# A change to a kernel

A Trainium2 kernel in raw Bass. Each change is traced through the code before it is run; then its result is given, and at the end why.

## The inputs

From the reference program:

~~~python
kernel_name = 'mk_conv_seq_d2_conv_nhwc512_r4_1bac5c'
~~~

The reference program's inputs, by name, type and shape:

~~~text
x: float32 [4, 16, 16, 128]
L0_conv_ln_g: float32 [128]
L0_conv_ln_b: float32 [128]
L0_conv_wq: float32 [128, 128]
L0_conv_bq: float32 [128]
L0_conv_wv: float32 [128, 128]
L0_conv_bv: float32 [128]
L0_conv_dw_w: float32 [128, 1, 7, 7]
L0_conv_dw_b: float32 [128]
L0_conv_pw_w: float32 [2, 128, 1, 1]
L0_conv_mq_w: float32 [128, 128]
L0_conv_mq_b: float32 [128]
L0_conv_mk_w: float32 [128, 128]
L0_conv_mk_b: float32 [128]
L0_conv_mv_w: float32 [128, 128]
L0_conv_mv_b: float32 [128]
L0_conv_mo_w: float32 [128, 128]
L0_conv_mo_b: float32 [128]
L0_conv_mlp_w: float32 [128, 128]
L0_conv_mlp_b: float32 [128]
L1_conv_gn_gamma: float32 [128]
L1_conv_gn_beta: float32 [128]
L1_conv_wq: float32 [128, 128]
L1_conv_bq: float32 [128]
L1_conv_wk: float32 [128, 128]
L1_conv_bk: float32 [128]
L1_conv_wv: float32 [128, 128]
L1_conv_bv: float32 [128]
L1_conv_wo: float32 [128, 128]
L1_conv_bo: float32 [128]
~~~

## The kernel

This version passes the check below. Parts that the changes do not touch are left out, as marked.

~~~python
from contextlib import ExitStack
import concourse.bass as bass
from concourse import mybir
from concourse.alu_op_type import AluOpType as ALU
F32 = mybir.dt.float32
BF16 = mybir.dt.bfloat16
ACT = mybir.ActivationFunctionType
AX = mybir.AxisListType
P = 128
B, H, W, C = 4, 16, 16, 128
HW = H * W
S = HW // P
T = B * S
NH = 8
HD = C // NH
G = 2
PAIRS = NH // 2
KS, R = 7, 2
OH, OW = H // R, W // R
PIX = OH * OW
VW = 2 * HD + 2
LN_EPS, GN_EPS = 1e-5, 1e-6
# ... lines 23 to 32 left out
SHIFTS = sorted(((sy, sx) for sy in SHIFT_1D for sx in SHIFT_1D), key=lambda s: s != (0, 0))
# ... lines 34 to 50 left out
def build(nc, x, early, fold, mid, late, rows, ln_rows, out):
    ctx = ExitStack()
    with ctx:
        def sb(name, shape, dt=F32):
            return ctx.enter_context(nc.sbuf_tensor(name, shape, dt))
# ... lines 56 to 59 left out
        bank = [bank0] + [score[:, j] for j in range(PAIRS)] + [ctx.enter_context(nc.psum_tensor(f"bank{i}", [P, 512], F32)) for i in range(5, 8)]
# ... lines 61 to 65 left out
        ones_row = sb("ones_row", [1, P])
        ones_col = sb("ones_col", [P, 1])
        warm = sb("warm", [P, P], BF16)
        eps = sb("eps", [P, 1])
        scratch = sb("scratch", [P, 4])
        neg_half = sb("neg_half", [P, B])
        def w(name):
            for n, (at, _) in PLACE.items():
                if name in at:
                    return packs[n][:, at[name][0]:at[name][1]]
            raise KeyError(name)
        def r(name):
            i = ROWS.index(name)
            return row[:, i * C:(i + 1) * C]
# ... lines 80 to 87 left out
        colsum = sb("colsum", [1, C])
        q_bias = sb("q_bias", [P, HW])
        m_q = sb("m_q", [P, C])
# ... lines 91 to 97 stand in the diff
        mlp_wg = sb("mlp_wg", [P, C])
        msa_bias = sb("msa_bias", [P, C])
        out_bias = sb("out_bias", [P, C])
# ... lines 101 to 114 left out
        sampled = sb("sampled", [P, B, PIX])
        k_t = sb("k_t", [P, B, PIX])
# ... lines 117 to 119 left out
        s_sub = sb("s_sub", [P, 2, NH, PIX])
# ... lines 121 to 123 left out
        att_t = sb("att_t", [P, 2, P])
        z = sb("z", [P, T, C])
        zst = sb("zst", [P, T, 6])
# ... lines 127 to 137 stand in the diff
        gmean = sb("gmean", [P, B])
        dev2 = sb("dev2", [P, B])
        gve = sb("gve", [P, B])
        grs = sb("grs", [P, B])
        x_gn = sb("x_gn", [P, B, HW])
        q1 = sb("q1", [P, B, HW])
        k1 = sb("k1", [P, B, HW])
        v1 = sb("v1", [P, B, S, C + 1])
        nmax1 = sb("nmax1", [P, T])
        p1 = sb("p1", [P, 2, S, HW])
        p1_t = sb("p1_t", [P, 2, S, S, P])
        rec1 = sb("rec1", [P, T])
        y = sb("y", [P, T, C])
        stages = {
            "loads and constants": """x_in0 x_in1 x_in2 early_in fold_in mid_in late_in rows_in lnrow_in xst_in
# ... lines 153 to 164 stand in the diff
        }
        s = {n: sem(n) for group in stages.values() for n in group.split()}
        block = ctx.enter_context(nc.Block())
# ... lines 168 to 172 left out
        def conv_views(n, g, k):
# ... lines 174 to 177 left out
            dst = bank[5][k * BLK:(k + 1) * BLK, 0:G * PIX].rearrange("p (yb x) -> p yb x", x=OW)[:, G * y0:G * y1, x0:x1_]
# ... lines 179 to 181 left out
            return bank[5 + i % 3]
        ATT_T, MSA = slice(HW, HW + P), slice(HW + P, HW + 2 * P)
        def value_half(copy, eng, e, g, done):
# ... lines 185 to 190 stand in the diff
            at = HW if b == 1 else 0
            return bank[max(b - 1, 0)][:, at:at + HW]
        def probs_out(copy, eng, b, t):
            eng.wait_ge(s[f"p1t{t}_mm"], b + 1)
            if b >= 2:
                eng.wait_ge(s["av1_mm"], 2 * (b - 2) + t + 1)
# ... lines 197 to 202 stand in the diff
        def _(sp):
            for b in range(G):
                sp.dma_start(x_hw[:, S * b:S * b + S, :], x_hw_dram[:, b]).then_inc(s[f"x_in{b}"], 16)
            sp.dma_start(packs["early"][:, :], early).then_inc(s["early_in"], 16)
            sp.dma_start(row[:, :], rows).then_inc(s["rows_in"], 16)
            sp.dma_start(x_hw[:, halves(1), :].rearrange("p (b s) c -> p b s c", s=S), x_hw_dram[:, G:B]).then_inc(s["x_in2"], 16)
# ... lines 209 to 212 left out
            sp.dma_start(packs["late"][:, :], late).then_inc(s["late_in"], 16)
# ... lines 214 to 216 left out
            for i in (T - 2, T - 1):
                sp.wait_ge(s["y_ok"], i + 1)
                t = i % S
                sp.dma_start(out_dram[:, B - 1, t * C:(t + 1) * C], y[:, i, :]).then_inc(s["y_out"], 16)
            sp.wait_ge(s["y_out"], 16 * (B + 1))
        @block.gpsimd
        def _(pool):
# ... lines 224 to 237 left out
            def norm_affine(h):
# ... lines 239 to 241 left out
                pool.tensor_tensor(x_g[:, t], x_hat[:, t], gb[:, 0:C].unsqueeze(1).to_broadcast([P, 4, C]), ALU.mult).then_inc(s["xg_ok"], 1)
                pool.wait_ge(s["xg_ok"], h + 1)
                pool.tensor_tensor(x_ln[:, t], x_g[:, t], gb[:, C:2 * C].unsqueeze(1).to_broadcast([P, 4, C]), ALU.add).then_inc(s["xln_ok"], 1)
            norm_affine(0)
            pool.wait_ge(s["mid_in"], 16)
            pool.tensor_copy(v_blk[:, :, :, 2 * HD:VW],
                             w("ones_mask").unsqueeze(1).unsqueeze(1).to_broadcast([P, B, PAIRS, 2])).then_inc(s["vones_set"], 1)
            norm_affine(1)
            pool.wait_ge(s["bilin_ok"], G)
            pool.wait_ge(s["msabias_ok"], 1)
            pool.wait_ge(s["xst_in"], 16)
            pool.tensor_tensor(x_res[:, :, :], x_st[:, :, :].rearrange("p b (s c) -> p (b s) c", s=S),
                               msa_bias[:, :].unsqueeze(1).to_broadcast([P, T, C]), ALU.add).then_inc(s["xres_ok"], 1)
            pool.wait_ge(s["k_ok"], 1)
            pool.tensor_tensor(k_blk[:, :, G:B].rearrange("p e b q -> p e (b q)"), k_t[:, G:B].rearrange("p b q -> p (b q)").unsqueeze(1).to_broadcast([P, 2, G * PIX]),
                               w("head_of").unsqueeze(2).to_broadcast([P, 2, G * PIX]), ALU.mult).then_inc(s["kblk_p"], 1)
            pool.wait_ge(s["late_in"], 16)
            pool.tensor_scalar(mlp_wg[:, :], w("mlp_w"), w("ln_g"), None, ALU.mult).then_inc(s["mlpw_ok"], 1)
# ... lines 260 to 270 stand in the diff
                pool.tensor_tensor(grs[:, i], gve[:, i], neg_half[:, i], ALU.pow).then_inc(s["grs_ok"], 1)
# ... lines 272 to 287 stand in the diff
            act.wait_ge(s["consts"], 1)
            act.activation(scratch[:, 0:1], eps[:, :], ACT.Sqrt)
            act.wait_ge(s["aggr"], 4)
            act.activation(sd[:, halves(0)], mv[:, halves(0), 1], ACT.Sqrt, bias=eps[:, 0:1]).then_inc(s["sdev"], 1)
            act.wait_ge(s["qbias_mm"], 1)
            act.copy(q_bias[:, :].rearrange("c (r s n) -> c r s n", r=2, s=S),
                     bank[5][:, 0:C].rearrange("c (r n) -> c r n", r=2).unsqueeze(2).to_broadcast([P, 2, S, C // 2])).then_inc(s["qbias_ok"], 1)
            act.wait_ge(s["aggr"], 8)
            act.activation(sd[:, halves(1)], mv[:, halves(1), 1], ACT.Sqrt, bias=eps[:, 0:1]).then_inc(s["sdev"], 1)
            act.wait_ge(s["shift_ok"], 1)
            for i in range(4, T):
                act.activation(x_hat[:, i], x_hw[:, i], ACT.Identity, scale=rstd[:, i:i + 1],
                               bias=shift[:, i - 4:i - 3]).then_inc(s["hat_a"], 1)
            def phases_out(g):
                act.wait_ge(s["move_a"], g + 1)
                act.copy(q_ph[:, g, 0:2].rearrange("p k n -> p (k n)"), bank[3][:, 0:2 * G * PIX]).then_inc(s["qph_a"], 1)
            def gelu_half(g):
                act.wait_ge(s["conv_mm"], g + 1)
                act.activation(o_act[:, 2 * g:2 * g + 2].rearrange("c b y x -> c y b x"),
                               bank[5][:, 0:G * PIX].rearrange("c (y b x) -> c y b x", b=G, x=OW), ACT.Gelu, bias=w("dw_b")).then_inc(s["gelu_ok"], 1)
# ... lines 308 to 310 left out
            def hats_half(g):
# ... lines 312 to 314 left out
                act.activation(hat_y[:, g].rearrange("p s q -> p (s q)"), abs_y[:, g], ACT.Relu, scale=-1.0, bias=1.0).then_inc(s["hy_ok"], 1)
# ... lines 316 to 320 left out
            act.copy(m_kv[:, :], bank[7][:, 0:2 * C]).then_inc(s["m_kv_ok"], 1)
            tanh_half(0)
            act.wait_ge(s["foldq_mm"], 1)
            act.copy(m_q[:, :], bank[6][:, 0:C]).then_inc(s["m_q_ok"], 1)
            hats_half(0)
            for j, name in enumerate(("mq_b", "mk_b", "mv_b")):
                act.activation(cols[:, j:j + 1], bank[6][:, C + j:C + j + 1], ACT.Identity,
                               bias=w(name)).then_inc(s["cols_ok"], 1)
            act.wait_ge(s["cols_ok"], 3)
            act.wait_ge(s["qh_mm"], 1)
            act.activation(qh[:, 0:512], bank[4][:, :], ACT.Identity, bias=cols[:, 0:1]).then_inc(s["qh_ok"], 1)
            value_half(act.copy, act, 1, 0, s["v_odd"])
            gelu_half(1)
            act.activation(scratch[:, 2:3], eps[:, :], ACT.Exp)
# ... lines 335 to 352 stand in the diff
                if i >= 2:
                    act.wait_ge(s["av_mm"], i - 1)
                act.activation(p_t[:, i % 2].rearrange("p j q -> p (j q)"), tile_bank(i)[:, :], ACT.Exp).then_inc(s["exp_ok"], 1)
            def att_tile(i):
                act.wait_ge(s["attt_mm"], i + 1)
# ... lines 358 to 392 stand in the diff
            gelu_image(3)
            def value_copy(b):
                act.wait_ge(s["v1_mm"], b + 1)
                act.copy(v1[:, b, :, 0:C], bank[1][:, 0:HW].rearrange("p (s c) -> p s c", s=S)).then_inc(s["v1_ok"], 1)
            def exp_image(b):
# ... lines 398 to 400 left out
                for t in range(S):
                    act.activation(p1[:, b % 2, t], bank[5 + b % 2][:, t * HW:(t + 1) * HW], ACT.Exp,
                                   bias=nmax1[:, 2 * b + t:2 * b + t + 1]).then_inc(s["p1_ok"], 1)
# ... lines 404 to 419 left out
        def _(dve):
# ... lines 421 to 457 left out
            scale = (H / R) / 2 * 0.5 * (W - 1)
            def rows_apart(g):
                dve.wait_ge(s["tanh_ok"], g + 1)
                dve.wait_ge(s["mid_in"], 16)
                dve.scalar_tensor_tensor(out=dist_y[:, g], in0=tanh[:, g, 1].unsqueeze(1).to_broadcast([P, S, G * PIX]), scalar=scale,
                                         in1=gy, op0=ALU.mult, op1=ALU.add).then_inc(s["dy_ok"], 1)
            def sample_weights(g):
                dve.scalar_tensor_tensor(out=dist_x[:, g], in0=tanh[:, g, 0], scalar=scale,
                                         in1=gx, op0=ALU.mult, op1=ALU.add).then_inc(s["dx_ok"], 1)
                dve.wait_ge(s["dx_ok"], g + 1)
                dve.tensor_scalar(falling_x[:, g], dist_x[:, g], -1.0, 1.0, ALU.mult, ALU.add).then_inc(s["fx_ok"], 1)
                dve.wait_ge(s["fx_ok"], g + 1)
                dve.scalar_tensor_tensor(out=hat_x[:, g], in0=dist_x[:, g], scalar=1.0,
                                         in1=falling_x[:, g], op0=ALU.add, op1=ALU.min).then_inc(s["hx_ok"], 1)
            def bilinear(g):
                dve.wait_ge(s["hx_ok"], g + 1)
                dve.wait_ge(s["hy_ok"], g + 1)
                dve.scalar_tensor_tensor(out=bilin[:, g], in0=hat_x[:, g].unsqueeze(1).to_broadcast([P, S, G * PIX]), scalar=0.0,
                                         in1=hat_y[:, g], op0=ALU.max, op1=ALU.mult).then_inc(s["bilin_ok"], 1)
            def sample_out(g):
                dve.wait_ge(s["interp_mm"], g + 1)
                dve.tensor_copy(sampled[:, 2 * g:2 * g + 2, :].rearrange("p b t -> p (b t)"), bank[0][:, 0:G * PIX]).then_inc(s["sampled_ok"], 1)
# ... lines 480 to 489 left out
            value_half(dve.tensor_copy, dve, 0, 0, s["v_even"])
            scores = score[:, :, 0:2 * PIX].rearrange("p j (e q) -> p j e q", q=PIX)
            def max_tile(i):
                dve.wait_ge(s["s_mm"], PAIRS * (i + 1))
                dve.tensor_reduce(smax[:, i % 2].rearrange("p (j e) -> p j e", e=2), scores, AX.X, ALU.max).then_inc(s["smax_ok"], 1)
            def shift_tile(i):
                dve.wait_ge(s["smax_ok"], i + 1)
                if i >= 2:
                    dve.wait_ge(s["pt_mm"], i - 1)
                dve.tensor_tensor(s_sub[:, i % 2].rearrange("p (j e) q -> p j e q", e=2), scores,
                                  smax[:, i % 2].rearrange("p (j e) -> p j e", e=2).unsqueeze(3).to_broadcast([P, PAIRS, 2, PIX]),
                                  ALU.subtract).then_inc(s["ssub_ok"], 1)
            def av(i):
                return tile_bank(i)[:, 0:PAIRS * VW].rearrange("p (j d) -> p j d", d=VW)
            def recip_tile(i):
                dve.wait_ge(s["av_mm"], i + 1)
                dve.reciprocal(recip[:, i % 2].rearrange("p (j e) -> p j e", e=2), av(i)[:, :, 2 * HD:VW]).then_inc(s["recip_ok"], 1)
            def norm_tile(i):
                dve.wait_ge(s["recip_ok"], i + 1)
                if i >= 2:
                    dve.wait_ge(s["attt_mm"], i - 1)
                dve.tensor_tensor(att[:, i % 2].rearrange("p (j e d) -> p j e d", j=PAIRS, e=2),
                                  av(i)[:, :, 0:2 * HD].rearrange("p j (e d) -> p j e d", e=2),
                                  recip[:, i % 2].rearrange("p (j e) -> p j e", e=2).unsqueeze(3).to_broadcast([P, PAIRS, 2, HD]),
                                  ALU.mult).then_inc(s["att_ok"], 1)
            def z_tile(i):
                dve.wait_ge(s["msa_mm"], i + 1)
                dve.wait_ge(s["xres_ok"], 1)
                dve.tensor_tensor(z[:, i], tile_bank(i)[:, MSA], x_res[:, i], ALU.add).then_inc(s["z_ok"], 1)
            def z_stats(i):
                dve.wait_ge(s["z_ok"], i + 1)
                dve.bn_stats(zst[:, i], z[:, i]).then_inc(s["zst_ok"], 1)
            def z_aggr(i):
                dve.wait_ge(s["zst_ok"], i + 1)
                dve.bn_aggr(zmv[:, i], zst[:, i]).then_inc(s["zmv_ok"], 1)
            def z_var(b):
                dve.wait_ge(s["zmv_ok"], 2 * b + 2)
                dve.tensor_scalar(zve[:, 2 * b:2 * b + 2], zmv[:, 2 * b:2 * b + 2, 1], LN_EPS, None, ALU.add).then_inc(s["zve_ok"], 1)
            def zhat_image(b):
# ... lines 529 to 567 stand in the diff
            def gn_aggr(b):
                dve.wait_ge(s["gst_ok"], b + 1)
                dve.bn_aggr(gmv[:, b], gst[:, b]).then_inc(s["gmv_ok"], 1)
            def gn_square(n):
                dve.wait_ge(s["dev_mm"], n + 1)
                for b in GN_SETS[n]:
                    dve.tensor_scalar(dev2[:, b:b + 1], bank[0][:, b:b + 1], bank[0][:, b:b + 1], None, ALU.mult).then_inc(s["dev2_ok"], 1)
# ... lines 575 to 582 stand in the diff
                dve.wait_ge(s["grs_ok"], n + 1)
                dve.tensor_scalar(x_gn[:, b], x1_t[:, b], gmean[:, b:b + 1], grs[:, b:b + 1],
# ... lines 585 to 591 stand in the diff
                t = slice(2 * b, 2 * b + 2)
                dve.wait_ge(s["s1_mm"], b + 1)
                dve.tensor_reduce(nmax1[:, t], bank[5 + b % 2][:, :].rearrange("p (t m) -> p t m", t=2), AX.X, ALU.max,
                                  negate=True).then_inc(s["nmax1_ok"], 1)
            def finish_tile(b, t):
                i = 2 * b + t
                dve.wait_ge(s["x1res_ok"], b + 1)
                dve.wait_ge(s["av1_mm"], i + 1 if b >= 2 else 2 * b + 2)
                dve.reciprocal(rec1[:, i:i + 1], av_bank(b, t)[:, t * HW + C:t * HW + C + 1]).then_inc(s["rec1_ok"], 1)
                dve.wait_ge(s["rec1_ok"], i + 1)
                dve.scalar_tensor_tensor(out=y[:, i], in0=av_bank(b, t)[:, t * HW:t * HW + C], scalar=rec1[:, i:i + 1], in1=x1_res[:, i],
                                         op0=ALU.mult, op1=ALU.add).then_inc(s["y_ok"], 1)
# ... lines 604 to 656 stand in the diff
            max_image(1)
            project_out(2)
            finish_image(0)
            max_image(2)
            project_out(3)
# ... lines 662 to 669 left out
        def _(pe):
            def mm(o, l, r_, start=True, stop=True, **k):
                return pe.matmul(o, l, r_, start=start, stop=stop, **k)
            def keep_warm(n, at=4):
                for _ in range(n):
                    mm(bank[at][:, :], warm[:, :], warm[:, :].unsqueeze(1).to_broadcast([P, 4, P]))
# ... lines 676 to 696 left out
            def conv_half(g, first, last):
# ... lines 698 to 739 left out
            def query_half(h):
# ... lines 741 to 744 left out
                mm(bank[(4, 7)[h]][:, :], m_q[:, :], x_ln[:, halves(h), :].rearrange("p t c -> p (t c)")).then_inc(s["qh_mm"], 1)
            def coord_half(g):
                pe.wait_ge(s["gelu_ok"], g + 1)
                if g == 1:
                    pe.wait_ge(s["v_even"], 1)
                    pe.wait_ge(s["v_odd"], 1)
                for d in range(2):
                    m = mm(bank[(1, 0)[g]][:, d * G * PIX:(d + 1) * G * PIX], w("pw")[:, 1 - d:2 - d].to_broadcast([P, P]),
                           o_act[:, 2 * g:2 * g + 2].rearrange("c b y x -> c (b y x)"))
                m.then_inc(s["coord_mm"], 1)
            def residual_bias():
# ... lines 756 to 770 stand in the diff
                    for t in range(S):
                        for e in range(2):
                            m = mm(bank[0][e * PIX:(e + 1) * PIX, b * PIX:(b + 1) * PIX], bilin[:, g, t, b * PIX:(b + 1) * PIX],
                                   x_hw[:, 2 * (G * g + b) + t].rearrange("p (t e) -> p t e", e=2)[:, :, e],
                                   start=(t == 0), stop=(t == S - 1))
                m.then_inc(s["interp_mm"], 1)
            def key_half(g):
# ... lines 778 to 785 stand in the diff
                               m_kv[:, C:2 * C].rearrange("p (j e d) -> p j e d", j=PAIRS, e=2)[:, :, e])
                m.then_inc(s["v_mm"], 1)
            def score_tile(i):
                b = i // S
                pe.wait_ge(s["kblk_ok" if b < G else "kblk_p"], 1)
                if i % 4 == 0:
                    pe.wait_ge(s["qh_ok"], i // 4 + 1)
                if i >= 1:
                    pe.wait_ge(s["ssub_ok"], i)
                for j in range(PAIRS):
                    h = slice(j * 2 * HD, (j + 1) * 2 * HD)
                    mm(bank[1 + j][:, 0:2 * PIX], qh[h, i * P:(i + 1) * P], k_blk[h, :, b],
                       tile_position=(j * 2 * HD, 0)).then_inc(s["s_mm"], 1)
            def transpose_scores(i):
                pe.wait_ge(s["ssub_ok"], i + 1)
# ... lines 801 to 809 stand in the diff
                    m = pe.transpose(tile_bank(i)[:, j * P:(j + 1) * P],
                                     s_sub[:, i % 2, 2 * j:2 * j + 2].rearrange("p h q -> p (h q)"), w("ident"))
                m.then_inc(s["pt_mm"], 1)
            def value_tile(i):
                b = i // S
                pe.wait_ge(s["exp_ok"], i + 1)
                pe.wait_ge(s["v_even"], b // G + 1)
                pe.wait_ge(s["v_odd"], b // G + 1)
                for j in range(PAIRS):
                    m = mm(tile_bank(i)[:, j * VW:(j + 1) * VW], p_t[:, i % 2, j], v_blk[:, b, j])
                m.then_inc(s["av_mm"], 1)
            def att_transpose(i):
                pe.wait_ge(s["att_ok"], i + 1)
                pe.transpose(tile_bank(i)[:, ATT_T], att[:, i % 2], w("ident")).then_inc(s["attt_mm"], 1)
            def out_project(i):
                pe.wait_ge(s["attt_ok"], i + 1)
                mm(tile_bank(i)[:, MSA], att_t[:, i % 2], w("mo_w")).then_inc(s["msa_mm"], 1)
            def z_transpose(b):
                pe.wait_ge(s["z_ok"], 2 * b + 2)
# ... lines 829 to 839 left out
                m.then_inc(s["zt_mm"], 1)
            def mlp_image(b):
                pe.wait_ge(s["zt_ok"], b + 1)
                pe.wait_ge(s["mlpw_ok"], 1)
                if b < 2:
                    pe.wait_ge(s["ssub_ok"], T)
                else:
                    pe.wait_ge(s["z_ok"], T - 3 + b)
                mm(bank[3 + b][:, 0:HW], mlp_wg[:, :], z_t[:, 2 * b:2 * b + 2, :].rearrange("c s q -> c (s q)")).then_inc(s["mlp_mm"], 1)
            N = len(SHIFTS)
            conv_half(0, 0, 6)
            move_half(1)
            conv_half(0, 6, N)
            fold_keys()
            coord_half(0)
            conv_half(1, 0, 5)
            query_half(0)
# ... lines 857 to 902 stand in the diff
                if b < 2:
                    pe.wait_ge(s["x1res_ok"], b + 1)
                else:
                    pe.wait_ge(s["k1_ok"], b - 1)
                mm(bank[3 + b % 2][:, 0:HW], wq1g[:, :], x_gn[:, b])
# ... lines 908 to 914 stand in the diff
                    m = mm(bank[1][:, t * C:(t + 1) * C], x_gn[:, b, t * P:(t + 1) * P], w_vog[:, :])
                m.then_inc(s["v1_mm"], 1)
            def score_image(b):
                pe.wait_ge(s["q1_ok"], b + 1)
                pe.wait_ge(s["k1_ok"], b + 1)
                if b < 2:
                    pe.wait_ge(s["x1res_ok"], b + 3)
                else:
                    pe.wait_ge(s["p1_ok"], 2 * (b - 1))
                for t in range(S):
                    m = mm(bank[5 + b % 2][:, t * HW:(t + 1) * HW], q1[:, b, t * P:(t + 1) * P], k1[:, b])
                m.then_inc(s["s1_mm"], 1)
            def transpose_tile(b, t):
                pe.wait_ge(s["p1_ok"], 2 * b + t + 1)
                if b >= 1:
                    pe.wait_ge(s[f"p1t{t}_ok"], b)
# ... lines 931 to 937 stand in the diff
            def transpose_image(b):
                for t in range(S):
                    transpose_tile(b, t)
            def value_rows(b, t):
                pe.wait_ge(s["v1_ok"], b + 1)
# ... lines 943 to 949 stand in the diff
                    pe.wait_ge(s["k1_ok"], 3 + t)
                elif b == 2:
                    pe.wait_ge(s["v1_ok"], B)
                for j in range(S):
                    m = mm(av_bank(b, t)[:, t * HW:t * HW + C + 1], p1_t[:, b % 2, t, j], v1[:, b, j], start=(j == 0), stop=(j == S - 1))
                m.then_inc(s["av1_mm"], 1)
# ... lines 956 to 996 stand in the diff
            score_image(1)
            transpose_image(0)
# ... lines 999 to 1069 left out
~~~

## The check

Each version is built for the chip and then run in the instruction-level simulator with its race detector on. The run must end, and the outputs must be finite and agree with the reference within bounds. A version can fail by a data race, a semaphore race, a deadlock, NaN or inf, wrong values, a read of memory that it has not written, or a refusal by the build. The simulator fills memory that was never written with NaN and refuses most reads of bytes that still belong to an earlier tile. The race detector takes semaphore waits and drains, with what follows from them, as order. Queue order serves between TensorE's matmuls and transposes, except in the row-tile case below; on another engine it does not order a compute instruction's write after an earlier compute instruction's read, whatever the distance. It also counts as data races, when nothing orders them, two engines on one PSUM bank and 32-partition quadrant, reads included; two matmuls from different row tiles of one tiling mode into one bank and quadrant; and two Pool instructions in which different Q7 cores both read or both write the same 16 partitions, the cores being counted from each operand's start partition. A wait on an engine's compute instruction covers its earlier compute instructions. Most reads of SBUF or PSUM bytes last written under another tensor's name are refused, padding included.

## Change 1, to the kernel above

~~~diff
--- before.py
+++ after.py
@@ -91,7 +91,8 @@
         m_kv = sb("m_kv", [P, 2 * C])
         w_vo = sb("w_vo", [P, C])
         cols = sb("cols", [P, 3])
-        cols1 = sb("cols1", [P, 3])
+        cols1 = sb("cols1", [P, 2])
+        mlp_col = sb("mlp_col", [P, 1])
         wq1g = sb("wq1g", [P, C])
         wk1g = sb("wk1g", [P, C])
         w_vog = sb("w_vog", [P, C])
@@ -127,11 +128,11 @@
         zmv = sb("zmv", [P, T, 2])
         zve = sb("zve", [P, T])
         zrs = sb("zrs", [P, T])
+        z_shift = sb("z_shift", [P, T])
         z_hat = sb("z_hat", [P, T, C])
         z_t = sb("z_t", [P, T, P])
         gel_t = sb("gel_t", [P, B, HW])
         x1_t = sb("x1_t", [P, B, HW])
-        z_res = sb("z_res", [P, T, C])
         x1_res = sb("x1_res", [P, T, C])
         gst = sb("gst", [P, B, 6])
         gmv = sb("gmv", [P, B, 2])
@@ -153,12 +154,12 @@
                 warm_set ones_set consts vones_set v1ones_set""",
             "norm of x": "stats aggr sdev rstd_ok shift_ok hat_ok hat_a xg_ok xln_ok",
             "folded weights": """colsum_mm colsum_ok qbias_mm qbias_ok foldq_mm m_q_ok cols_ok foldkv_mm m_kv_ok
-                fold1_mm w_vo_ok cols1_ok outbias_mm outbias_ok msabias_mm msabias_ok mlpw_ok gamma_ok""",
+                fold1_mm w_vo_ok cols1_ok outbias_mm outbias_ok msabias_mm msabias_ok mlpcol_ok mlpw_ok gamma_ok""",
             "convolution": """q_mm q_out wd_ok move_a move_v qph_a qph_v conv_mm gelu_ok""",
             "sampling": "coord_mm tanh_ok dx_ok dy_ok fx_ok ay_ok hx_ok hy_ok bilin_ok interp_mm sampled_ok",
             "queries, keys, values": "qh_mm qh_ok k_mm k_ok kblk_ok kblk_p v_mm v_even v_odd",
             "attention": """s_mm smax_ok ssub_ok pt_mm exp_ok av_mm recip_ok att_ok attt_mm attt_ok msa_mm xres_ok z_ok""",
-            "norm of z and MLP": "zst_ok zmv_ok zve_ok zrs_ok zhat_ok zt_mm zt_ok mlp_mm gel_ok zres_ok x1t_ok gelt_mm x1res_ok",
+            "norm of z and MLP": "zst_ok zmv_ok zve_ok zrs_ok zshift_ok zhat_ok zt_mm zt_ok mlp_mm gel_ok x1t_ok x1rows_mm x1res_ok",
             "group norm": "gst_ok gmv_ok dev_mm dev2_ok gvar_mm gve_ok gmean_ok grs_ok xgn_ok",
             "second attention": """qk_mm q1_ok k1_ok v1_mm v1_ok s1_mm nmax1_ok p1_ok p1t0_mm p1t1_mm p1t0_ok p1t1_ok
                 av1_mm rec1_ok y_ok y_out""",
@@ -185,6 +186,8 @@
             h = slice(e * PIX, (e + 1) * PIX)
             eng.wait_ge(s["v_mm"], g + 1)
             eng.wait_ge(s["vones_set"], 1)
+            if g == 1:
+                eng.wait_ge(s["k_ok"], 1)
             copy(v_blk[h, 2 * g:2 * g + 2, :, e * HD:(e + 1) * HD].rearrange("p b j d -> p (b j) d"),
                  bank[0][h, 0:G * PAIRS * HD].rearrange("p (n d) -> p n d", d=HD)).then_inc(done, 1)
         def query_image(b):
@@ -197,6 +200,8 @@
             copy(p1_t[:, b % 2, t].rearrange("p j q -> p (j q)"), bank[(2, 0)[t]][:, 0:HW]).then_inc(s[f"p1t{t}_ok"], 1)
         def av_bank(b, t):
             return bank[{(2, 1): 1, (3, 0): 3, (3, 1): 4}.get((b, t), 7)]
+        def gn_bank(n):
+            return bank[(1, 7)[n]]
         def zt_bank(b):
             return bank[2 if b % 2 == 0 else 7]
         @block.sync
@@ -260,11 +265,6 @@
             def z_scale(b):
                 pool.wait_ge(s["zve_ok"], b + 1)
                 pool.tensor_tensor(zrs[:, 2 * b:2 * b + 2], zve[:, 2 * b:2 * b + 2], neg_half[:, 0:2], ALU.pow).then_inc(s["zrs_ok"], 1)
-            def residual(b):
-                pool.wait_ge(s["z_ok"], 2 * b + 2)
-                pool.wait_ge(s["outbias_ok"], 1)
-                pool.tensor_tensor(z_res[:, 2 * b:2 * b + 2, :], z[:, 2 * b:2 * b + 2, :],
-                                   out_bias[:, :].unsqueeze(1).to_broadcast([P, S, C]), ALU.add).then_inc(s["zres_ok"], 1)
             def gn_pow(n):
                 i = slice(GN_SETS[n].start, GN_SETS[n].stop)
                 pool.wait_ge(s["gve_ok"], n + 1)
@@ -272,16 +272,12 @@
             z_scale(0)
             pool.tensor_scalar(wq1g[:, :], w("wq1"), w("gn_gamma"), None, ALU.mult)
             pool.tensor_scalar(wk1g[:, :], w("wk1"), w("gn_gamma"), None, ALU.mult)
+            z_scale(1)
+            z_scale(2)
             pool.wait_ge(s["w_vo_ok"], 1)
             pool.tensor_scalar(w_vog[:, :], w_vo[:, :], w("gn_gamma"), None, ALU.mult).then_inc(s["gamma_ok"], 1)
-            z_scale(1)
-            residual(0)
-            residual(1)
-            z_scale(2)
             z_scale(3)
             gn_pow(0)
-            residual(2)
-            residual(3)
             gn_pow(1)
         @block.scalar
         def _(act):
@@ -335,18 +331,19 @@
             tanh_half(1)
             act.wait_ge(s["msabias_mm"], 1)
             act.copy(msa_bias[:, :], bank[6][:, 0:C]).then_inc(s["msabias_ok"], 1)
+            act.activation(mlp_col[:, :], bank[6][:, C:C + 1], ACT.Identity, bias=w("mlp_b")).then_inc(s["mlpcol_ok"], 1)
             hats_half(1)
             def fold_out():
                 act.wait_ge(s["fold1_mm"], 1)
                 act.copy(w_vo[:, :], bank[0][:, 0:C]).then_inc(s["w_vo_ok"], 1)
-                for j, name in enumerate(("bq1", "bk1", "mlp_b")):
+                for j, name in enumerate(("bq1", "bk1")):
                     act.activation(cols1[:, j:j + 1], bank[0][:, C + j:C + j + 1], ACT.Identity, bias=w(name)).then_inc(s["cols1_ok"], 1)
             def query_out():
                 act.wait_ge(s["qh_mm"], 2)
                 act.activation(qh[:, 512:1024], bank[7][:, :], ACT.Identity, bias=cols[:, 0:1]).then_inc(s["qh_ok"], 1)
             def key_out():
-                act.wait_ge(s["k_mm"], 2)
-                act.activation(k_t[:, G:B, :].rearrange("c b q -> c (b q)"), bank[7][:, 0:G * PIX], ACT.Identity,
+                act.wait_ge(s["v_mm"], 2)
+                act.activation(k_t[:, G:B, :].rearrange("c b q -> c (b q)"), bank[0][:, G * PIX:2 * G * PIX], ACT.Identity,
                                bias=cols[:, 1:2]).then_inc(s["k_ok"], 1)
             def exp_tile(i):
                 act.wait_ge(s["pt_mm"], i + 1)
@@ -358,35 +355,47 @@
                 if i >= 2:
                     act.wait_ge(s["msa_mm"], i - 1)
                 act.copy(att_t[:, i % 2], tile_bank(i)[:, ATT_T]).then_inc(s["attt_ok"], 1)
+            def zhat_image(b):
+                act.wait_ge(s["zshift_ok"], b + 1)
+                for i in (2 * b, 2 * b + 1):
+                    act.activation(z_hat[:, i], z[:, i], ACT.Identity, scale=zrs[:, i:i + 1], bias=z_shift[:, i:i + 1]).then_inc(s["zhat_ok"], 1)
             def zt_image(b):
                 act.wait_ge(s["zt_mm"], b + 1)
                 act.copy(z_t[:, 2 * b:2 * b + 2, :].rearrange("c s q -> c (s q)"), zt_bank(b)[:, 0:HW]).then_inc(s["zt_ok"], 1)
             def gelu_image(b):
                 act.wait_ge(s["mlp_mm"], b + 1)
-                act.activation(gel_t[:, b], bank[3 + b][:, 0:HW], ACT.Gelu, bias=cols1[:, 2:3]).then_inc(s["gel_ok"], 1)
-            for i in range(T - 1):
-                if i >= 2:
-                    att_tile(i - 2)
-                exp_tile(i)
-                if i == 0:
-                    query_out()
-                if i == 1:
-                    key_out()
-                    value_half(act.copy, act, 1, 1, s["v_odd"])
-                if i == 3:
-                    fold_out()
+                act.activation(gel_t[:, b], bank[3 + b][:, 0:HW], ACT.Gelu, bias=mlp_col[:, :]).then_inc(s["gel_ok"], 1)
+            exp_tile(0)
+            query_out()
+            exp_tile(1)
+            exp_tile(2)
+            att_tile(0)
+            key_out()
+            value_half(act.copy, act, 1, 1, s["v_odd"])
+            exp_tile(3)
+            att_tile(1)
+            exp_tile(4)
+            att_tile(2)
+            exp_tile(5)
+            att_tile(3)
+            exp_tile(6)
+            att_tile(4)
+            zhat_image(0)
+            exp_tile(7)
+            att_tile(5)
+            act.activation(scratch[:, 3:4], eps[:, :], ACT.Gelu)
+            zhat_image(1)
+            zt_image(0)
+            att_tile(6)
+            act.wait_ge(s["mlpcol_ok"], 1)
+            gelu_image(0)
+            zt_image(1)
+            att_tile(7)
+            gelu_image(1)
+            fold_out()
+            zhat_image(2)
             act.wait_ge(s["outbias_mm"], 1)
             act.copy(out_bias[:, :], bank[0][:, 0:C]).then_inc(s["outbias_ok"], 1)
-            exp_tile(T - 1)
-            att_tile(T - 3)
-            zt_image(0)
-            act.activation(scratch[:, 3:4], eps[:, :], ACT.Gelu)
-            zt_image(1)
-            att_tile(T - 2)
-            act.wait_ge(s["cols1_ok"], 3)
-            gelu_image(0)
-            gelu_image(1)
-            att_tile(T - 1)
             zt_image(2)
             gelu_image(2)
             zt_image(3)
@@ -529,39 +538,18 @@
                 dve.wait_ge(s["zrs_ok"], b + 1)
                 for i in (2 * b, 2 * b + 1):
                     dve.tensor_scalar(z_hat[:, i], z[:, i], zmv[:, i, 0:1], zrs[:, i:i + 1], ALU.subtract, ALU.mult).then_inc(s["zhat_ok"], 1)
+            def z_offset(b):
+                dve.wait_ge(s["zrs_ok"], b + 1)
+                dve.scalar_tensor_tensor(out=z_shift[:, 2 * b:2 * b + 2], in0=zmv[:, 2 * b:2 * b + 2, 0], scalar=-1.0, in1=zrs[:, 2 * b:2 * b + 2],
+                                         op0=ALU.mult, op1=ALU.mult).then_inc(s["zshift_ok"], 1)
             def x1_image(b):
                 dve.wait_ge(s["gel_ok"], b + 1)
                 dve.tensor_tensor(x1_t[:, b], gel_t[:, b], zt_bank(b)[:, HW:2 * HW], ALU.add).then_inc(s["x1t_ok"], 1)
             def x1_residual(b):
-                dve.wait_ge(s["gelt_mm"], b + 1)
-                dve.wait_ge(s["zres_ok"], b + 1)
+                dve.wait_ge(s["x1rows_mm"], b + 1)
+                dve.wait_ge(s["outbias_ok"], 1)
                 dve.tensor_tensor(x1_res[:, 2 * b:2 * b + 2], bank[3 + b][:, HW:2 * HW].rearrange("p (s c) -> p s c", s=S),
-                                  z_res[:, 2 * b:2 * b + 2], ALU.add).then_inc(s["x1res_ok"], 1)
-            max_tile(0)
-            shift_tile(0)
-            rows_apart(1)
-            for i in range(T - 1):
-                if i >= 2:
-                    recip_tile(i - 2)
-                    norm_tile(i - 2)
-                if i >= 3:
-                    z_tile(i - 3)
-                max_tile(i + 1)
-                if i >= 3:
-                    z_stats(i - 3)
-                shift_tile(i + 1)
-                if i == 0:
-                    sample_weights(1)
-                    bilinear(1)
-                    sample_out(1)
-                if i >= 3:
-                    z_aggr(i - 3)
-                if i == 1:
-                    value_half(dve.tensor_copy, dve, 0, 1, s["v_even"])
-                if i >= 4 and i % 2 == 0:
-                    z_var((i - 4) // 2)
-                if i >= 5 and i % 2 == 1:
-                    zhat_image((i - 5) // 2)
+                                  out_bias[:, :].unsqueeze(1).to_broadcast([P, S, C]), ALU.add).then_inc(s["x1res_ok"], 1)
             def gn_stats(b):
                 dve.wait_ge(s["x1t_ok"], b + 1)
                 dve.bn_stats(gst[:, b], x1_t[:, b]).then_inc(s["gst_ok"], 1)
@@ -575,8 +563,8 @@
             def gn_var(n):
                 i = slice(GN_SETS[n].start, GN_SETS[n].stop)
                 dve.wait_ge(s["gvar_mm"], n + 1)
-                dve.tensor_scalar(gve[:, i], bank[0][:, B + i.start:B + i.stop], GN_EPS, None, ALU.add).then_inc(s["gve_ok"], 1)
-                dve.tensor_copy(gmean[:, i], bank[0][:, 2 * B + i.start:2 * B + i.stop]).then_inc(s["gmean_ok"], 1)
+                dve.tensor_scalar(gve[:, i], gn_bank(n)[:, B + i.start:B + i.stop], GN_EPS, None, ALU.add).then_inc(s["gve_ok"], 1)
+                dve.tensor_copy(gmean[:, i], gn_bank(n)[:, i]).then_inc(s["gmean_ok"], 1)
             def norm_image(b):
                 n = b // 2
                 dve.wait_ge(s["gmean_ok"], n + 1)
@@ -585,7 +573,7 @@
                                   ALU.subtract, ALU.mult).then_inc(s["xgn_ok"], 1)
             def project_out(b):
                 dve.wait_ge(s["qk_mm"], b + 1)
-                dve.wait_ge(s["cols1_ok"], 3)
+                dve.wait_ge(s["cols1_ok"], 2)
                 dve.tensor_scalar(q1[:, b], bank[3 + b % 2][:, 0:HW], cols1[:, 0:1], C ** -0.5, ALU.add, ALU.mult).then_inc(s["q1_ok"], 1)
                 dve.tensor_scalar(k1[:, b], bank[3 + b % 2][:, HW:2 * HW], cols1[:, 1:2], None, ALU.add).then_inc(s["k1_ok"], 1)
             def max_image(b):
@@ -604,53 +592,99 @@
             def finish_image(b):
                 for t in range(S):
                     finish_tile(b, t)
-            recip_tile(T - 3)
-            norm_tile(T - 3)
-            z_tile(T - 4)
-            z_stats(T - 4)
-            z_aggr(T - 4)
-            recip_tile(T - 2)
-            norm_tile(T - 2)
-            z_tile(T - 3)
-            zhat_image(1)
-            z_stats(T - 3)
-            recip_tile(T - 1)
-            norm_tile(T - 1)
-            z_aggr(T - 3)
+            max_tile(0)
+            shift_tile(0)
+            max_tile(1)
+            shift_tile(1)
+            rows_apart(1)
+            sample_weights(1)
+            bilinear(1)
+            max_tile(2)
+            shift_tile(2)
+            recip_tile(0)
+            norm_tile(0)
+            sample_out(1)
+            max_tile(3)
+            shift_tile(3)
+            recip_tile(1)
+            z_tile(0)
+            norm_tile(1)
+            value_half(dve.tensor_copy, dve, 0, 1, s["v_even"])
+            max_tile(4)
+            z_stats(0)
+            shift_tile(4)
+            z_tile(1)
+            recip_tile(2)
+            z_aggr(0)
+            norm_tile(2)
+            max_tile(5)
+            z_stats(1)
+            shift_tile(5)
+            z_tile(2)
+            recip_tile(3)
+            z_aggr(1)
+            norm_tile(3)
+            z_var(0)
+            max_tile(6)
+            z_stats(2)
+            shift_tile(6)
+            z_tile(3)
+            recip_tile(4)
+            z_aggr(2)
+            norm_tile(4)
+            z_offset(0)
+            max_tile(7)
+            z_stats(3)
+            shift_tile(7)
+            z_tile(4)
+            recip_tile(5)
+            z_aggr(3)
+            norm_tile(5)
+            z_var(1)
+            z_stats(4)
+            z_tile(5)
+            recip_tile(6)
+            z_aggr(4)
+            norm_tile(6)
+            z_stats(5)
+            z_offset(1)
+            z_aggr(5)
+            recip_tile(7)
             z_var(2)
+            norm_tile(7)
+            z_tile(6)
+            z_stats(6)
             x1_image(0)
-            z_tile(T - 2)
+            z_offset(2)
+            gn_stats(0)
             x1_image(1)
-            gn_stats(0)
+            gn_aggr(0)
             gn_stats(1)
-            z_tile(T - 1)
-            gn_aggr(0)
+            z_tile(7)
             gn_aggr(1)
-            z_stats(T - 2)
-            z_stats(T - 1)
-            z_aggr(T - 2)
-            z_aggr(T - 1)
+            z_stats(7)
+            z_aggr(6)
+            gn_square(0)
+            z_aggr(7)
             z_var(3)
-            gn_square(0)
-            zhat_image(2)
             x1_residual(0)
             gn_var(0)
+            x1_image(2)
             zhat_image(3)
             norm_image(0)
             norm_image(1)
+            gn_stats(2)
             x1_residual(1)
-            x1_image(2)
-            gn_stats(2)
-            project_out(0)
-            x1_residual(2)
             x1_image(3)
             gn_stats(3)
             gn_aggr(2)
             gn_aggr(3)
+            x1_residual(2)
+            gn_square(1)
+            project_out(0)
+            gn_var(1)
+            project_out(1)
             x1_residual(3)
-            gn_square(1)
-            project_out(1)
-            gn_var(1)
             max_image(0)
             norm_image(2)
             norm_image(3)
@@ -756,15 +790,17 @@
                 pe.wait_ge(s["cols_ok"], 3)
                 pe.wait_ge(s["mid_in"], 16)
                 mm(bank[6][:, 0:C], cols[:, 2:3].to_broadcast([P, P]), w("mo_w"), stop=False)
-                mm(bank[6][:, 0:C], ones_row[:, :], r("mo_b"), start=False).then_inc(s["msabias_mm"], 1)
+                mm(bank[6][:, 0:C], ones_row[:, :], r("mo_b"), start=False)
+                pe.wait_ge(s["late_in"], 16)
+                mm(bank[6][:, C:C + 1], w("mlp_w"), w("ln_b")).then_inc(s["msabias_mm"], 1)
             def fold_second():
                 pe.wait_ge(s["late_in"], 16)
                 pe.wait_ge(s["v_even"], G)
                 pe.wait_ge(s["v_odd"], G)
                 mm(bank[0][:, 0:C], w("wv1T"), w("wo1"))
                 mm(bank[0][:, C:C + 1], w("wq1"), w("gn_beta"))
-                mm(bank[0][:, C + 1:C + 2], w("wk1"), w("gn_beta"))
-                mm(bank[0][:, C + 2:C + 3], w("mlp_w"), w("ln_b")).then_inc(s["fold1_mm"], 1)
+                m = mm(bank[0][:, C + 1:C + 2], w("wk1"), w("gn_beta"))
+                m.then_inc(s["fold1_mm"], 1)
             def sample_half(g):
                 pe.wait_ge(s["bilin_ok"], g + 1)
                 for b in range(G):
@@ -778,8 +814,8 @@
                 pe.wait_ge(s["sampled_ok"], g + 1)
                 pe.wait_ge(s["m_kv_ok"], 1)
                 if g == 1:
-                    pe.wait_ge(s["qh_ok"], 2)
-                mm(bank[7][:, 0:G * PIX], m_kv[:, 0:C], sampled[:, 2 * g:2 * g + 2, :].rearrange("p b t -> p (b t)")).then_inc(s["k_mm"], 1)
+                    pe.wait_ge(s["sampled_ok"], 2)
+                mm(bank[(7, 0)[g]][:, g * G * PIX:(g + 1) * G * PIX], m_kv[:, 0:C], sampled[:, 2 * g:2 * g + 2, :].rearrange("p b t -> p (b t)")).then_inc(s["k_mm"], 1)
                 for b in range(G):
                     for e in range(2):
                         m = mm(bank[0][e * PIX:(e + 1) * PIX, b * PIX:(b + 1) * PIX], sampled[:, G * g + b],
@@ -801,9 +837,9 @@
                 if i == 0:
                     pe.wait_ge(s["gelu_ok"], G)
                 if i == 1:
-                    pe.wait_ge(s["msabias_ok"], 1)
+                    pe.wait_ge(s["mlpcol_ok"], 1)
                 if i == 2:
-                    pe.wait_ge(s["k_ok"], 1)
+                    pe.wait_ge(s["qh_ok"], 2)
                 if i >= 3:
                     pe.wait_ge(s["z_ok"], i - 2)
                 for j in range(PAIRS):
@@ -857,46 +893,64 @@
             sample_half(0)
             conv_half(1, 5, 8)
             key_half(0)
-            conv_half(1, 8, N)
+            conv_half(1, 8, 12)
             score_tile(0)
+            conv_half(1, 12, N)
+            residual_bias()
             coord_half(1)
-            residual_bias()
+            score_tile(1)
             query_half(1)
-            for i in range(T - 1):
-                score_tile(i + 1)
-                transpose_scores(i)
-                if i >= 2:
-                    att_transpose(i - 2)
-                if i >= 1:
-                    value_tile(i - 1)
-                if i >= 2:
-                    out_project(i - 2)
-                if i == 0:
-                    sample_half(1)
-                if i == 1:
-                    key_half(1)
-                if i == 2:
-                    fold_second()
-            def gelu_transpose(b):
-                pe.wait_ge(s["gel_ok"], b + 1)
+            transpose_scores(0)
+            score_tile(2)
+            transpose_scores(1)
+            value_tile(0)
+            sample_half(1)
+            score_tile(3)
+            transpose_scores(2)
+            att_transpose(0)
+            value_tile(1)
+            out_project(0)
+            key_half(1)
+            transpose_scores(3)
+            score_tile(4)
+            att_transpose(1)
+            value_tile(2)
+            out_project(1)
+            score_tile(5)
+            transpose_scores(4)
+            att_transpose(2)
+            value_tile(3)
+            out_project(2)
+            score_tile(6)
+            transpose_scores(5)
+            att_transpose(3)
+            value_tile(4)
+            out_project(3)
+            score_tile(7)
+            transpose_scores(6)
+            att_transpose(4)
+            value_tile(5)
+            out_project(4)
+            def x1_transpose(b):
+                pe.wait_ge(s["x1t_ok"], b + 1)
                 for t in range(S):
-                    m = pe.transpose(bank[3 + b][:, HW + t * P:HW + (t + 1) * P], gel_t[:, b, t * P:(t + 1) * P], w("ident"))
-                m.then_inc(s["gelt_mm"], 1)
+                    m = pe.transpose(bank[3 + b][:, HW + t * P:HW + (t + 1) * P], x1_t[:, b, t * P:(t + 1) * P], w("ident"))
+                m.then_inc(s["x1rows_mm"], 1)
             def gn_mean(n):
                 i = slice(GN_SETS[n].start, GN_SETS[n].stop)
                 pe.wait_ge(s["gmv_ok"], i.stop)
                 if n == 0:
                     pe.wait_ge(s["outbias_ok"], 1)
+                    pe.wait_ge(s["ssub_ok"], T)
                 else:
-                    pe.wait_ge(s["gmean_ok"], n)
+                    pe.wait_ge(s["x1t_ok"], B)
                 mm(bank[0][:, i], w("group_rest"), gmv[:, i, 0]).then_inc(s["dev_mm"], 1)
+                mm(gn_bank(n)[:, i], w("group_mean"), gmv[:, i, 0])
+                mm(gn_bank(n)[:, B + i.start:B + i.stop], w("group_mean"), gmv[:, i, 1], stop=False)
             def gn_spread(n):
                 i = slice(GN_SETS[n].start, GN_SETS[n].stop)
-                variance = bank[0][:, B + i.start:B + i.stop]
                 pe.wait_ge(s["dev2_ok"], i.stop)
-                mm(variance, w("group_mean"), gmv[:, i, 1], stop=False)
-                mm(variance, w("group_mean"), dev2[:, i], start=False)
-                mm(bank[0][:, 2 * B + i.start:2 * B + i.stop], w("group_mean"), gmv[:, i, 0]).then_inc(s["gvar_mm"], 1)
+                mm(gn_bank(n)[:, B + i.start:B + i.stop], w("group_mean"), dev2[:, i], start=False).then_inc(s["gvar_mm"], 1)
             def project_qk(b):
                 pe.wait_ge(s["xgn_ok"], b + 1)
                 pe.wait_ge(s["gamma_ok"], 1)
@@ -908,7 +962,7 @@
                 mm(bank[3 + b % 2][:, HW:2 * HW], wk1g[:, :], x_gn[:, b]).then_inc(s["qk_mm"], 1)
             def project_v(b):
                 if b == 0:
-                    pe.wait_ge(s["z_ok"], T)
+                    pe.wait_ge(s["gmean_ok"], 1)
                 else:
                     pe.wait_ge(s["v1_ok"], b)
                 for t in range(S):
@@ -931,7 +985,7 @@
                 elif t == 0:
                     pe.wait_ge(s["x1t_ok"], 3)
                 else:
-                    pe.wait_ge(s["gmean_ok"], 2)
+                    pe.wait_ge(s["dev2_ok"], B)
                 for j in range(S):
                     m = pe.transpose(bank[(2, 0)[t]][:, j * P:(j + 1) * P], p1[:, b % 2, t, j * P:(j + 1) * P], w("ident"))
                 m.then_inc(s[f"p1t{t}_mm"], 1)
@@ -943,7 +997,7 @@
                 pe.wait_ge(s["v1ones_set"], 1)
                 pe.wait_ge(s[f"p1t{t}_ok"], b + 1)
                 if (b, t) == (0, 0):
-                    pe.wait_ge(s["x1t_ok"], B)
+                    pe.wait_ge(s["gmean_ok"], 2)
                 elif t == 0 and b < 3:
                     pe.wait_ge(s["y_ok"], 2 * b)
                 elif b == 3:
@@ -956,41 +1010,43 @@
             def value_image(b):
                 for t in range(S):
                     value_rows(b, t)
-            pe.wait_ge(s["w_vo_ok"], 1)
-            pe.wait_ge(s["cols1_ok"], 3)
-            mm(bank[0][:, 0:C], w("bv1").to_broadcast([P, P]), w("wo1"), stop=False)
-            mm(bank[0][:, 0:C], w("gn_beta").to_broadcast([P, P]), w_vo[:, :], start=False, stop=False)
-            mm(bank[0][:, 0:C], ones_row[:, :], r("bo1"), start=False).then_inc(s["outbias_mm"], 1)
-            transpose_scores(T - 1)
-            att_transpose(T - 3)
-            value_tile(T - 2)
-            out_project(T - 3)
+            def output_bias():
+                pe.wait_ge(s["w_vo_ok"], 1)
+                pe.wait_ge(s["cols1_ok"], 2)
+                mm(bank[0][:, 0:C], w("bv1").to_broadcast([P, P]), w("wo1"), stop=False)
+                mm(bank[0][:, 0:C], w("gn_beta").to_broadcast([P, P]), w_vo[:, :], start=False, stop=False)
+                mm(bank[0][:, 0:C], ones_row[:, :], r("bo1"), start=False).then_inc(s["outbias_mm"], 1)
+            transpose_scores(7)
+            att_transpose(5)
+            value_tile(6)
+            out_project(5)
             z_transpose(0)
-            value_tile(T - 1)
+            value_tile(7)
+            att_transpose(6)
             z_transpose(1)
-            att_transpose(T - 2)
             mlp_image(0)
+            out_project(6)
+            att_transpose(7)
             mlp_image(1)
-            out_project(T - 2)
-            att_transpose(T - 1)
+            fold_second()
+            out_project(7)
             keep_warm(2, 1)
-            out_project(T - 1)
-            gelu_transpose(0)
-            gelu_transpose(1)
+            output_bias()
+            x1_transpose(0)
+            x1_transpose(1)
             keep_warm(2, 1)
+            z_transpose(2)
             gn_mean(0)
-            keep_warm(2, 1)
+            mlp_image(2)
             gn_spread(0)
-            z_transpose(2)
             z_transpose(3)
-            mlp_image(2)
+            mlp_image(3)
             project_qk(0)
-            mlp_image(3)
-            gelu_transpose(2)
             project_v(0)
-            gelu_transpose(3)
+            x1_transpose(2)
             project_qk(1)
             gn_mean(1)
+            x1_transpose(3)
             score_image(0)
             gn_spread(1)
             project_v(1)
~~~

### Trace

1. The diff in order.
 - SBUF: `cols1` shrinks to 2 columns, `mlp_col` and `z_shift` are new, `z_res` goes.
 - Semaphores: `mlpcol_ok`, `zshift_ok` and `x1rows_mm` come; `zres_ok` and `gelt_mm` go.
 - `value_half` waits `k_ok` for g=1. `gn_bank` gives banks 1 and 7.
 - Pool: `residual` is removed; `z_scale(1)` and `z_scale(2)` precede the `w_vo_ok` wait.
 - ACT: `mlp_col` from bank 6, `key_out` from bank 0, `zhat_image(0..2)`, flattened schedule.
 - DVE: `z_offset`, new `x1_residual`, `gn_var` sources, flattened schedule.
 - PE: MLP bias in `residual_bias`, `key_half(1)` in bank 0, `x1_transpose`, variance group split over `gn_mean` and `gn_spread`, changed waits, flattened schedule.

2. Space and names. `z_res` was 8*128*4 = 4096 bytes per partition; the new tensors add tens of bytes. `mlp_col` is written by ACT after `msabias_mm`. ACT reads it only after `act.wait_ge(s["mlpcol_ok"], 1)`. `z_shift` is written by `z_offset` and read after `zshift_ok`. Waits on `cols1_ok` are now 2, matching two activations.

3. Bank 6. `residual_bias` waits `cols_ok` 3, so ACT has finished the earlier columns C..C+2, and by ACT's completions the m_q copy too. The `msa` group is complete when the third matmul, at column C, starts. Its `first_mm` clears only bits, and nothing accumulates afterwards. `msabias_mm` moved to that last matmul, so ACT reads no bank still being written. Does tile 1 overwrite column C early? `transpose_scores(1)` waits `mlpcol_ok` 1, after both ACT reads. `mlp_w` is ordered by `late_in`, `ln_b` by `early_in`.

4. Bank 0 in `key_half(1)`. K goes to columns 128:256 and V to 0:128. Both follow `sampled_ok` 2, so the DVE read of interpolation results is over. Could ACT read K while PE writes V? `key_out` waits `v_mm` 2, which comes after K and V. Could DVE read bank 0 during `key_out`? `value_half` for g=1 waits `k_ok` 1. The two value halves then use partitions 0-63 and 64-127, different quadrants. `fold_second` waits `v_even` and `v_odd` 2, so the bank is free.

5. Bank 7: `transpose_scores(2)` waits `qh_ok` 2, which is the ACT read of query half 1. Keys of g=1 no longer use it. The start of `query_half` is left out, but its waits are unchanged and its earlier users still precede it.

6. First trips for deadlock. PE: score 0, conv tail, bias, coord 1, score 1 (`ssub_ok` 1), query 1, transpose 0, score 2 (`ssub_ok` 2). DVE does shifts 0 and 1 without `pt_mm`, then needs `tanh_ok` 2. ACT gets there after `gelu_half(1)`, whose conv tail precedes. `hats_half(1)` follows `msabias_mm`, already issued. DVE max 2 needs `s_mm` 12 and shift 2 needs `pt_mm` 1; both are met. PE value 0 needs `exp_ok` 1, `sample_half(1)` needs `bilin_ok` 2, and score 3 needs `ssub_ok` 3. ACT exp 2 follows transpose 2. `key_half(1)` needs DVE's `sample_out(1)`, which sits before max 3. DVE then meets `v_mm` 2 and `k_ok` 1. No cycle.

7. Middle trip, i=5. Transpose 5 needs `z_ok` 3; DVE's `z_tile(2)` needs `msa_mm` 3, issued before. ACT exp 5 needs `av_mm` 4, value tile 3, also before. Slot reuse: `recip_tile(5)` rewrites recip[1], read by norm 3. Its `av_mm` 6 comes after PE's `att_transpose(4)`, which waited `att_ok` 5, so the read is ordered. `max_tile(i)` rewrites smax after scores that waited `ssub_ok` i. Both hold without queue order.

8. Last trips. ACT `zhat_image(0)` needs `zshift_ok` 1, which DVE gives before `max_tile(7)`. PE `z_transpose(0)` follows `transpose_scores(7)`, hence `ssub_ok` 8, so bank 2 is free. For `z_transpose(1)`, bank 7 held tile 5. Lines of `z_transpose` are left out, so its exact z_hat wait is unseen. With the z_hat order, ACT's `zhat_image(1)` follows `zshift_ok` 2, given after `z_stats(5)` waited `z_ok` 6, so tile 5 is read out. `mlp_image(0)` needs `zt_ok` 1; `gelu_image(0)` then `zt_image(1)` free `mlp_image(1)`. `fold_second` follows, so ACT's `fold_out` after `gelu_image(1)` is satisfied.

9. Is `zhat_ok`, now raised by ACT (1..6) and DVE (7, 8), a semaphore race? `z_transpose(2)` would want up to 6. DVE's `zhat_image(3)` comes after `x1_image(2)`, which waits `gel_ok` 3. That needs `mlp_mm` 3, issued after `z_transpose(2)`. So DVE cannot supply an increment for that wait. Closed by `dve.wait_ge(s["gel_ok"], b + 1)` with b=2.

10. Bank reuse of `zt_bank`. `z_transpose(2)` writes bank 2 after `x1_transpose(1)` waited `x1t_ok` 2, so DVE has read banks 2 and 7. `x1_transpose(b)` writes bank 3+b columns 256:512 after `x1t_ok` b+1, later than the ACT Gelu read. Its result is gelu + z in rows, so adding only `out_bias` equals the old sum. z_hat by scale and bias gives z*rs - mean*rs, also equal.

11. Group norm. Set 0: mean in bank 1 columns 0:2, variance 4:6. The mean starts first, then the variance group opens; between it and `gn_spread(0)` only `mlp_image(2)` runs, in bank 5. The group's bits survive. Set 1 uses bank 7; between come `x1_transpose(3)` (bank 6) and `score_image(0)` (bank 5). `dev_mm` is on the bank 0 matmul, so DVE's `gn_square` reads bank 0 while PE writes 1 or 7: no collision. `gn_mean(1)` writes bank 0 after `x1t_ok` 4, later on DVE than `gn_square(0)`, and bank 7 after `x1_image(3)` read it.

12. Later users. `project_v(0)` in bank 1 waits `gmean_ok` 1, the last read of bank 1. `value_rows(0,0)` in bank 7 waits `gmean_ok` 2. `transpose_tile(0,1)` in bank 0 waits `dev2_ok` 4. `score_image(0)` in bank 5 waits `x1res_ok` 3.

13. Tail progress. DVE `gn_var(0)` needs `gn_spread(0)`, behind `mlp_image(2)`: `zt_ok` 3 comes from ACT after `outbias_mm`, issued earlier, and `z_ok` 7 is done. DVE `gn_var(1)` needs `gn_spread(1)`, behind `score_image(0)`: `q1_ok` 1 and `x1res_ok` 3 both precede it on DVE. `x1_residual(3)` needs `x1rows_mm` 4, already issued. Pool's `z_scale(2)` before the `w_vo_ok` wait avoids a cycle through `zhat_image(2)`, since that wait hangs on `fold_out`, earlier on ACT.

14. Every traced place closes. The riskiest new access is the shared `zhat_ok` count, closed by the `gel_ok` 3 wait in `x1_image(2)`; next is the split variance group, closed by bank 1 and bank 7 being untouched between its parts. The remaining risk is in left-out lines of `z_transpose` and `query_half`. The forecast is a pass.

Verdict before the run: it passes the check (chance of passing: 85 in 100).

### Result

The version passed the check.

## Why change 1 passed

A near version deadlocked:

~~~text
DeadlockException: Deadlock detected!
simulate(): machine quiescent with 27 timeline(s) still parked — deadlock:
  core 0 I-105: parked on SemWait { wait: SyncWait { sync_type: semaphore, id: 166, ant_name: Some("k_ok"), wait_mode: sem_ge_imm, wait_value: Some(1), wait_reg: None }, receive_overhead_ns: 35 }
  core 0 I-184: parked on SemWait { wait: SyncWait { sync_type: semaphore, id: 175, ant_name: Some("pt_mm"), wait_mode: sem_ge_imm, wait_value: Some(3), wait_reg: None }, receive_overhead_ns: 4 }
[cut]
~~~

From that version to this one:

~~~diff
--- before.py
+++ after.py
@@ -187,4 +187,6 @@
             eng.wait_ge(s["v_mm"], g + 1)
             eng.wait_ge(s["vones_set"], 1)
+            if g == 1:
+                eng.wait_ge(s["k_ok"], 1)
             copy(v_blk[h, 2 * g:2 * g + 2, :, e * HD:(e + 1) * HD].rearrange("p b j d -> p (b j) d"),
                  bank[0][h, 0:G * PAIRS * HD].rearrange("p (n d) -> p n d", d=HD)).then_inc(done, 1)
@@ -271,8 +273,8 @@
             pool.tensor_scalar(wq1g[:, :], w("wq1"), w("gn_gamma"), None, ALU.mult)
             pool.tensor_scalar(wk1g[:, :], w("wk1"), w("gn_gamma"), None, ALU.mult)
+            z_scale(1)
+            z_scale(2)
             pool.wait_ge(s["w_vo_ok"], 1)
             pool.tensor_scalar(w_vog[:, :], w_vo[:, :], w("gn_gamma"), None, ALU.mult).then_inc(s["gamma_ok"], 1)
-            z_scale(1)
-            z_scale(2)
             z_scale(3)
             gn_pow(0)
@@ -341,6 +343,6 @@
                 act.activation(qh[:, 512:1024], bank[7][:, :], ACT.Identity, bias=cols[:, 0:1]).then_inc(s["qh_ok"], 1)
             def key_out():
-                act.wait_ge(s["k_mm"], 2)
-                act.activation(k_t[:, G:B, :].rearrange("c b q -> c (b q)"), bank[7][:, 0:G * PIX], ACT.Identity,
+                act.wait_ge(s["v_mm"], 2)
+                act.activation(k_t[:, G:B, :].rearrange("c b q -> c (b q)"), bank[0][:, G * PIX:2 * G * PIX], ACT.Identity,
                                bias=cols[:, 1:2]).then_inc(s["k_ok"], 1)
             def exp_tile(i):
@@ -813,6 +815,6 @@
                 pe.wait_ge(s["m_kv_ok"], 1)
                 if g == 1:
-                    pe.wait_ge(s["qh_ok"], 2)
-                mm(bank[7][:, 0:G * PIX], m_kv[:, 0:C], sampled[:, 2 * g:2 * g + 2, :].rearrange("p b t -> p (b t)")).then_inc(s["k_mm"], 1)
+                    pe.wait_ge(s["sampled_ok"], 2)
+                mm(bank[(7, 0)[g]][:, g * G * PIX:(g + 1) * G * PIX], m_kv[:, 0:C], sampled[:, 2 * g:2 * g + 2, :].rearrange("p b t -> p (b t)")).then_inc(s["k_mm"], 1)
                 for b in range(G):
                     for e in range(2):
@@ -838,5 +840,5 @@
                     pe.wait_ge(s["mlpcol_ok"], 1)
                 if i == 2:
-                    pe.wait_ge(s["k_ok"], 1)
+                    pe.wait_ge(s["qh_ok"], 2)
                 if i >= 3:
                     pe.wait_ge(s["z_ok"], i - 2)
~~~

The easiest place to break is score tile 2. `tile_bank(2)` is bank 7, and PE issues `transpose_scores(2)` before `key_half(1)`. That transpose now waits `pe.wait_ge(s["qh_ok"], 2)`, which ACT gives in `query_out()` right after `exp_tile(0)`.

In the near version it waited `k_ok` 1. `k_ok` came from `key_out`, which needed `k_mm` 2 from `key_half(1)`, later on the same PE queue. ACT also stood at `exp_tile(2)`, ahead of `key_out`, waiting `pt_mm` 3. The message fits this: I-184 on `pt_mm` 3 is likely that ACT wait. I-105 on `k_ok` 1 is likely Pool's wait for the same increment, since its number is below the ACT one and the Pool block stands before the ACT block, with PE's last. The PE wait itself would then be among the cut lines.

The weaker wait is sound: it covers ACT's read of query half 1 in bank 7, and the g=1 keys left bank 7 for bank 0, columns 128:256. `key_out` then waits `v_mm` 2, and both value copies wait `k_ok` 1, which keeps DVE and ACT off one bank and quadrant. The rule is in the code: a wait must not need an increment from behind itself.

The near version held a second cycle that its run did not reach (not run alone): Pool waited `w_vo_ok` before `z_scale(1)`, while ACT needs `zshift_ok` 2 in `zhat_image(1)` before `fold_out()`. Moving `z_scale(1)` ahead opens it.

On a chip. No chip run of this version is shown, and a pass in the simulator leaves that open.

The trace in hindsight. The forecast was right. Steps 4, 5 and 6 decided it: bank 0 ordering, `qh_ok` 2 for bank 7, and the first trips without a cycle.

Step 13 is false in "avoids a cycle through zhat_image(2)". `fold_out()` stands before `zhat_image(2)` on ACT, so that wait closes no cycle. The true one runs through `z_scale(1)`, `zshift_ok` 2 and `zhat_image(1)`, which precedes `fold_out()`.

Step 14 ranked the `zhat_ok` count first, while the near run broke at `transpose_scores(2)`.

Step 8 rested on the left-out wait of `z_transpose`, step 5 on the start of `query_half`, step 9 on the count assumed for `z_transpose(2)`, step 11 on the unseen `GN_SETS`. The pass settles these for the checker only.

To carry over. When a flattened schedule moves a producer later on its queue, check each earlier wait on that queue, and each wait on the engines feeding it, for an increment that only the moved producer can cause. When the wait is weakened, check that the bank it guarded no longer holds the data.
